# A change to a kernel

A Trainium2 kernel in raw Bass. Each change is traced through the code before it is run; then its result is given, and at the end why.

## The inputs

From the reference program:

~~~python
kernel_name = 'mk_lm_tower_d1_tok_ids768_r4_78b94b'
~~~

The reference program's inputs, by name, type and shape:

~~~text
x: int32 [16, 128]
mask_BS_i1_0: int32 [16, 128]
L0_tok_word_emb: float32 [50257, 192]
L0_tok_pos_emb: float32 [512, 192]
L0_tok_type_emb: float32 [2, 192]
L0_tok_ln_gamma: float32 [192]
L0_tok_ln_beta: float32 [192]
L0_attn_w_qkv: float32 [576, 192]
L0_attn_w_proj: float32 [192, 192]
L0_attn_b_proj: float32 [192]
L0_ffn_Wsc: float32 [192, 4]
L0_ffn_bsc: float32 [4]
L0_ffn_W1c: float32 [4, 192, 768]
L0_ffn_b1c: float32 [4, 768]
L0_ffn_W2c: float32 [4, 768, 192]
L0_ffn_b2c: float32 [4, 192]
L0_ffn_Wsu: float32 [192, 4]
L0_ffn_bsu: float32 [4]
L0_ffn_W1u: float32 [4, 192, 768]
L0_ffn_b1u: float32 [4, 768]
L0_ffn_W2u: float32 [4, 768, 192]
L0_ffn_b2u: float32 [4, 192]
~~~

## The kernel

This version passes the check below. Parts that the changes do not touch are left out, as marked.

~~~python
from contextlib import ExitStack
import concourse.bass as bass
from concourse import mybir
F32 = mybir.dt.float32
F16 = mybir.dt.float16
BF16 = mybir.dt.bfloat16
I32 = mybir.dt.int32
ALU = mybir.AluOpType
ACT = mybir.ActivationFunctionType
AX = mybir.AxisListType.X
ds = bass.ds
P = 128
SEQS = 16
NT = SEQS
N = NT * P
D = 192
D2 = D - P
DX = 2 * P
HEADS = 12
HD = D // HEADS
RG = 4
CH = HEADS // RG
QC = CH * P
F = 768
FC = F // P
E = 4
# ... lines 27 to 29 left out
TT = TC + TU
EPS = 1e-5
XS = 2.0 ** 11
QS = 2.0 ** 4
VS = 2.0 ** -3
GS = 2.0 ** 6
UN = 1.0 / (XS * XS)
SCORE = HD ** -0.5 / (QS * QS)
TIE = 2.0 ** -28
WE = 2 * F + FC * D
def upto(engine, semaphore, count):
    if not isinstance(count, int) or count > 0:
        engine.wait_ge(semaphore, count)
def alone(engine, passed):
    engine.sem_inc(passed, 1)
def within(i, n):
    return not isinstance(i, int) or 0 <= i < n
def build(nc, ids, types, word, pos, type_emb, gamma, beta, wqkvp, b_proj,
          wr, br, wexp, b1, b2, xrows, prow_dram, out):
    with ExitStack() as ctx:
        def sb(name, shape, dt):
            return ctx.enter_context(nc.sbuf_tensor(name, shape, dt))
        def sem(name):
            return ctx.enter_context(nc.semaphore(name))
        ident = sb("ident", [P, P], F32)
        before = sb("before", [P, P], F16)
        ones = sb("ones", [P, P], F16)
        low_rows = sb("low_rows", [P, 1], F32)
        low_heads_i = sb("low_heads_i", [P, 1], I32)
        low_heads = sb("low_heads", [P, 1], F32)
        minus_half = sb("minus_half", [P, 1], F32)
        iota_s = sb("iota_s", [P, P], F32)
# ... lines 62 to 68 stand in the diff
        ty = sb("ty", [P, 2, D], F32)
# ... lines 70 to 72 left out
        wr_sb = sb("wr_sb", [P, 2, 2 * E], F32)
# ... lines 74 to 76 left out
        AC = 2 * QC + D + D
        w_hi = sb("w_hi", [P, AC], F16)
        w_lo = sb("w_lo", [P, AC], F16)
        w_mix = sb("w_mix", [P, AC], F16)
        w_tmp = sb("w_tmp", [P, AC], F16)
# ... lines 82 to 87 stand in the diff
        h = sb("h", [P, 2, D], F32)
        hb = sb("hb", [P, 4, D], F32)
        stats = sb("stats", [P, 3, 6], F32)
        mv = sb("mv", [P, 3, 2], F32)
        vare = sb("vare", [P, 3, 1], F32)
        rstd = sb("rstd", [P, 3, 1], F32)
        xn = sb("xn", [P, 2, DX], F32)
        att = sb("att", [P, DX], F32)
        t_hi = sb("t_hi", [P, 2 * DX], F16)
        t_lo = sb("t_lo", [P, 2 * DX], F16)
# ... lines 98 to 101 left out
        v_sb = sb("v_sb", [P, 2, HEADS, HD + 1], F32)
        rawmax = sb("rawmax", [P, RG, CH], F32)
        negmax = sb("negmax", [P, RG, CH], F32)
# ... lines 105 to 113 stand in the diff
        lg = sb("lg", [P, R2, E], F32)
# ... lines 115 to 123 left out
        scale = sb("scale", [P, R2], F32)
# ... lines 125 to 150 left out
        st = stage[:, :, :].rearrange("p a n -> p (a n)")
# ... lines 152 to 158 left out
        experts = sb("experts", [1, TT], I32)
        idx_in = sb("idx_in", [P, TT], I32)
        idx_out = sb("idx_out", [P, TT], I32)
        slot_scale = sb("slot_scale", [P, TT], F32)
        now_in = sb("now_in", [P, 2, 1], I32)
# ... lines 164 to 170 stand in the diff
        xg_lo = hs[:, F + 3 * DX:F + 4 * DX].bitcast(F16).rearrange("p (a d) -> p a d", a=2)
        yb = hs[:, F + 4 * DX:F + 4 * DX + D]
        y = hs[:, F + 4 * DX + D:F + 4 * DX + 3 * D].rearrange("p (a d) -> p a d", a=2)
        bank = ctx.enter_context(nc.psum_tensor("bank", [P, 8, 512], F32))
        T_BANK, Q_BANK = 6, 7
        s_ids, s_small, s_wqkv, s_biases = sem("s_ids"), sem("s_small"), sem("s_wqkv"), sem("s_biases")
        s_exp = [sem("s_exp0"), sem("s_exp1")]
        s_word = sem("s_word")
        s_out0, s_x = sem("s_out0"), sem("s_x")
        s_pm_st, s_pm_ld = sem("s_pm_st"), sem("s_pm_ld")
        s_gather, s_scatter = sem("s_gather"), sem("s_scatter")
        s_const, s_pconst, s_types, s_pt = sem("s_const"), sem("s_pconst"), sem("s_types"), sem("s_pt")
        s_dconst = sem("s_dconst")
        s_whi, s_wsplit, s_ehi, s_esplit = sem("s_whi"), sem("s_wsplit"), sem("s_ehi"), sem("s_esplit")
        s_warm = sem("s_warm")
        s_past_dve, s_past_pool, s_past_sp = sem("s_past_dve"), sem("s_past_pool"), sem("s_past_sp")
        s_tsel, s_e0, s_e = sem("s_tsel"), sem("s_e0"), sem("s_e")
# ... lines 188 to 190 left out
        s_rs = [sem(f"s_rs{n}") for n in range(3)]
        s_h1, s_hg, s_h, s_hb, s_xn = sem("s_h1"), sem("s_hg"), sem("s_h"), sem("s_hb"), sem("s_xn")
        s_T, s_Thi, s_Tlo = sem("s_T"), sem("s_Thi"), sem("s_Tlo")
        s_Q, s_K, s_VY = sem("s_Q"), sem("s_K"), sem("s_VY")
        s_qlow, s_q, s_khi, s_klo = sem("s_qlow"), sem("s_q"), sem("s_khi"), sem("s_klo")
        s_v, s_h2 = sem("s_v"), sem("s_h2")
        s_S = [sem(f"s_S{r}") for r in range(RG)]
        s_max, s_nmax = sem("s_max"), sem("s_nmax")
        s_P = [sem(f"s_P{r}") for r in range(RG)]
        s_PT = [sem(f"s_PT{r}") for r in range(RG)]
        s_PTe = [sem(f"s_PTe{r}") for r in range(RG)]
        s_O, s_rd, s_att = sem("s_O"), sem("s_rd"), sem("s_att")
        s_xn2 = sem("s_xn2")
        s_X2, s_x2t, s_L, s_lg = sem("s_X2"), sem("s_x2t"), sem("s_L"), sem("s_lg")
# ... lines 205 to 207 left out
        s_route = sem("s_route")
        s_pmc, s_pmT, s_pmt = sem("s_pmc"), sem("s_pmT"), sem("s_pmt")
        s_less, s_cnt = sem("s_less"), sem("s_cnt")
        s_now_in, s_now_out = sem("s_now_in"), sem("s_now_out")
# ... lines 212 to 214 left out
        s_ghi, s_glo = sem("s_ghi"), sem("s_glo")
# ... lines 216 to 233 stand in the diff
                    if t in (0, TC):
                        engine.wait_ge(s_route, 1 + (t == TC))
                    first = max(t - 1, 0)
# ... lines 237 to 254 left out
                one(t)
# ... lines 256 to 262 stand in the diff
                sp.dma_start(ty[:, n, :], type_emb[n:n + 1, :].broadcast_to([P, D])).then_inc(s_small, 16)
# ... lines 264 to 291 stand in the diff
            sp.dma_start(prow[:, :], prow_dram.unsqueeze(0).broadcast_to([P, N])).then_inc(s_pm_ld, 16)
            sp.wait_ge(s_pm_ld, 16)
# ... lines 294 to 305 stand in the diff
                               base=0, pattern=[[1, P]], channel_multiplier=-1).then_inc(s_const, 1)
            pool.wait_ge(s_const, 3)
            pool.memset(low_rows[P // 2:P, :], XS).then_inc(s_const, 1)
# ... lines 309 to 311 left out
            pool.tensor_tensor(pos_sb[:, :], pos_sb[:, :], ty[:, 0, :], ALU.add).then_inc(s_pt, 1)
            pool.tensor_tensor(ty[:, 1, :], ty[:, 1, :], ty[:, 0, :], ALU.subtract).then_inc(s_pt, 1)
            pool.tensor_copy(types_f[:, :], types_sb[:, :]).then_inc(s_types, 1)
# ... lines 315 to 366 stand in the diff
            pool.iota(iota_t[:, :], pattern=[[1, TC]], base=0, channel_multiplier=0,
                      allow_small_or_imprecise_dtypes=True).then_inc(s_const, 1)
            pool.iota(token1[:, :], pattern=[[P, NT]], base=1, channel_multiplier=1,
                      allow_small_or_imprecise_dtypes=True).then_inc(s_const, 1)
# ... lines 371 to 376 stand in the diff
                if within(g, TT):
                    if isinstance(g, int) and g in (0, TC):
# ... lines 379 to 385 stand in the diff
                        out=xg[:, par, :], out_offset=None, in_=xrows,
                        in_offset=bass.IndirectOffsetOnAxis(ap=now_in[:, par, :], axis=0)).then_inc(s_gather, 16)
                o, opar = t - 2, par
                if within(o, TT):
# ... lines 390 to 394 left out
                    pool.indirect_dma_start(
                        out=out, out_offset=bass.IndirectOffsetOnAxis(ap=now_out[:, opar, :], axis=0),
                        in_=y[:, opar, :], in_offset=None, bounds_check=N - 1, oob_is_err=False,
                        compute_op=ALU.add).then_inc(s_scatter, 16)
            slot_steps(pool, tiles, {})
            pool.wait_ge(s_scatter, 16 * TT)
        @block.scalar
# ... lines 402 to 423 stand in the diff
                                                   bias=negmax[:, r, c:c + 1], scale=SCORE)
                        ins.then_inc(s_P[r], 1)
                def evac_pt(r):
                    if within(i, NT):
                        act_e.wait_ge(s_PT[r], i + 1)
# ... lines 429 to 443 stand in the diff
                    act_e.activation(q_low[:, :], bank[:, Q_BANK, 0:QC], ACT.Copy,
                                     scale=low_heads[:, :]).then_inc(s_qlow, 1)
# ... lines 446 to 458 stand in the diff
            act_e.wait_ge(s_pmT, 1)
            act_e.activation(pmt[:, :], bank[0:NT, 2, 0:P], ACT.Copy).then_inc(s_pmt, 1)
            act_e.activation(q_low[0:1, 0:1], ident[0:1, 0:1], ACT.Gelu).then_inc(s_warm, 1)
# ... lines 462 to 480 left out
        def _(dve):
            stt = dve.scalar_tensor_tensor
            dve.wait_ge(s_const, 5)
            dve.tensor_scalar(low_heads_i[:, :], low_heads_i[:, :], HD, None, ALU.bitwise_and).then_inc(s_r, 1)
            dve.wait_ge(s_r, 1)
            dve.memset(v_sb[:, :, :, HD:HD + 1], 1.0).then_inc(s_v, 1)
# ... lines 487 to 505 stand in the diff
            def body(i, par):
                j, k = i + 2, i + 1
                def maxima(r):
                    if within(i, NT):
                        dve.wait_ge(s_S[r], i + 1)
                        dve.tensor_reduce(rawmax[:, r, :],
                                          bank[:, r, 0:QC].rearrange("p (c k) -> p c k", c=CH),
# ... lines 513 to 549 stand in the diff
                    stt(out=q_sb[:, 1 - par, :], in0=bank[:, Q_BANK, 0:QC], scalar=UN * QS, in1=q_low[:, :],
                        op0=ALU.mult, op1=ALU.subtract).then_inc(s_q, 1)
# ... lines 552 to 602 stand in the diff
                count[0] += 1
                ins.then_inc(s_r, 1)
                dve.wait_ge(s_r, count[0])
            dve.wait_ge(s_lg, NT)
# ... lines 607 to 742 left out
        def _(pe):
            pe.wait_ge(s_const, 5)
            pe.wait_ge(s_wsplit, 2)
            def five(out_ap, terms):
                for n, (lhs, rhs) in enumerate(terms):
                    ins = pe.matmul(out_ap, lhs, rhs, start=(n == 0), stop=(n == 4))
                return ins
# ... lines 750 to 756 stand in the diff
                    for r in range(RG):
                        upto(pe, s_P[r], i)
                        rows = slice(32 * r, 32 * r + 32)
                        for c in range(CH):
                            cols = slice(c * P, (c + 1) * P)
                            pe.matmul(bank[:, r, cols], q_sb[rows, par, cols], k_hi[rows, par, cols],
                                      start=True, stop=False)
# ... lines 764 to 785 stand in the diff
                        for c in range(CH):
                            hi, lo, mix = parts(base + c * P, P)
                            ins = five(bank[:, b, c * P:(c + 1) * P],
# ... lines 789 to 851 stand in the diff
            pe.transpose(bank[0:NT, 2, 0:P], pm_c[:, :], ident[:, :]).then_inc(s_pmT, 1)
# ... lines 853 to 857 left out
            def invert(u):
                n_t = TC if u == 0 else TU
                pe.wait_ge(s_perm, u + 1)
                at = bank[:, 7, 256:256 + 2 * n_t].rearrange("p (a t) -> p a t", a=2)
                for n in range(NT):
                    ins = pe.matmul(at, oh_s[:, n, :], oh_m[:, n, :, 0:n_t], start=(n == 0), stop=(n == NT - 1))
# ... lines 864 to 870 stand in the diff
                if within(t + 1, TT):
# ... lines 872 to 922 left out
def kernel(**inputs):
# ... lines 924 to 928 left out
    laid = {}
# ... lines 930 to 942 left out
    laid["wqkvp"] = halves(np.concatenate(twice + [w[:, 2 * D:], a["L0_attn_w_proj"].T], axis=1))
    wr = np.concatenate([a["L0_ffn_Wsc"], a["L0_ffn_Wsu"]], axis=1)
    laid["wr"] = halves(wr).transpose(1, 0, 2)
# ... lines 946 to 954 stand in the diff
    arrays, args = {}, []
    for name in _ORDER:
        arrays[f"in_{name}"] = np.ascontiguousarray(laid[name])
        args.append(nc.dram_tensor(f"in_{name}", laid[name].shape, mb.dt.from_np(laid[name].dtype),
                                   kind="ExternalInput").ap())
    args.append(nc.dram_tensor("xrows", (N, DX), mb.dt.float32).ap())
# ... lines 961 to 965 left out
~~~

## The check

Each version is built for the chip and then run in the instruction-level simulator with its race detector on. The run must end, and the outputs must be finite and agree with the reference within bounds. A version can fail by a data race, a semaphore race, a deadlock, NaN or inf, wrong values, a read of memory that it has not written, or a refusal by the build. The simulator fills memory that was never written with NaN and refuses most reads of bytes that still belong to an earlier tile.

## Change 1, to the kernel above

~~~diff
--- before.py
+++ after.py
@@ -62,7 +62,7 @@
         iota_t = sb("iota_t", [P, TC], F32)
         token1 = sb("token1", [P, NT], F32)
         tie = sb("tie", [P, 2 * N - P], BF16)
-        ids_sb = sb("ids_sb", [P, NT], I32)
+        ids_sb = sb("ids_sb", [P, NT + 1], I32)
         types_sb = sb("types_sb", [P, NT], I32)
         types_f = sb("types_f", [P, NT], F32)
         pos_sb = sb("pos_sb", [P, D], F32)
@@ -82,6 +82,7 @@
         stage = sb("stage", [P, 2, WE], F32)
         e_hi = sb("e_hi", [P, 2 * E, WE], F16)
         e_lo = sb("e_lo", [P, 2 * E, WE], F16)
+        piece_cols = ((0, 2 * F), (2 * F, WE))
         we = sb("we", [P, 2, D], F32)
         tsel = sb("tsel", [P, D], F32)
         h1 = sb("h1", [P, D], F32)
@@ -105,9 +106,11 @@
         probs = sb("probs", [P, RG, CH, P], F32)
         probs_t = sb("probs_t", [P, RG, CH, P], F32)
         rden = sb("rden", [P, HEADS, 1], F32)
-        h2 = sb("h2", [P, NT, D], F32)
+        HS = F + 4 * DX + 3 * D
+        hs = sb("hs", [P, HS], F32)
+        h2 = hs[:, 0:2 * D].rearrange("p (a d) -> p a d", a=2)
         xn2 = sb("xn2", [P, 2, DX], F32)
-        x2t = sb("x2t", [P, DX], F32)
+        x2t = sb("x2t", [P, 2, P], F32)
         logits = sb("logits", [P, NT, 2 * E], F32)
         R2 = NT * 2
         top = sb("top", [P, R2], F32)
@@ -164,7 +167,6 @@
         now_out = sb("now_out", [P, 2, 1], I32)
         act = st[:, N // 2:N // 2 + 2 * F].rearrange("p (a f) -> p a f", a=2)
         act_hi = st[:, N // 2 + 2 * F:N // 2 + 3 * F].bitcast(F16).rearrange("p (a f) -> p a f", a=2)
-        hs = h2[:, :, :].rearrange("p t d -> p (t d)")
         act_lo = hs[:, 0:F].bitcast(F16).rearrange("p (a f) -> p a f", a=2)
         xg = hs[:, F:F + 2 * DX].rearrange("p (a d) -> p a d", a=2)
         xg_hi = hs[:, F + 2 * DX:F + 3 * DX].bitcast(F16).rearrange("p (a d) -> p a d", a=2)
@@ -216,18 +218,25 @@
         s_Y, s_yb, s_y = sem("s_Y"), sem("s_yb"), sem("s_y")
         N_CONST = 8
         wide = lambda t: t.rearrange("p t d -> p (t d)")
+        all_hi, all_lo = wide(e_hi[:, :, :]), wide(e_lo[:, :, :])
         def steps(engine, body):
-            for i in range(-2, 3):
+            for i in range(-2, 5):
                 body(i, i % 2)
-            with engine.Fori(3, NT - 4, 2) as i:
+            with engine.Fori(5, NT - 4, 2) as i:
                 body(i, 1)
                 body(i + 1, 0)
-            for i in range(NT - 3, NT + 2):
+            for i in range(NT - 3, NT + 5):
                 body(i, i % 2)
+        def has_piece(i):
+            return within(i + 2, 4 * E)
+        def piece_at(i, par, tensor):
+            a, b = piece_cols[par]
+            return tensor[:, ds((i + 2 - par) * (WE // 2) + a, b - a)]
         def slot_steps(engine, body, after, looked_up=None):
             def lookup(first, n):
                 return nc.values_load_multi_w_load_instructions(
-                    experts[0:1, ds(first, n)], engines=[looked_up], min_val=0, max_val=2 * E - 1)[1]
+                    experts[0:1, ds(first, n)], engines=[looked_up], min_val=0, max_val=2 * E - 1,
+                    skip_runtime_bounds_check_because="a count of E - 1 comparisons, plus 0 or E")[1]
             def one(t, **kw):
                 e = (None, None)
                 if looked_up and 0 <= t <= TT:
@@ -256,7 +265,7 @@
         block = ctx.enter_context(nc.Block())
         @block.sync
         def _(sp):
-            sp.dma_start(ids_sb[:, :], ids).then_inc(s_ids, 16)
+            sp.dma_start(ids_sb[:, 0:NT], ids).then_inc(s_ids, 16)
             sp.dma_start(types_sb[:, :], types).then_inc(s_small, 16)
             sp.dma_start(pos_sb[:, :], pos).then_inc(s_small, 16)
             for n in range(2):
@@ -264,28 +273,34 @@
             sp.dma_start(gamma_sb[:, :], gamma.broadcast_to([P, D])).then_inc(s_small, 16)
             sp.dma_start(beta_sb[:, :], beta.broadcast_to([P, D])).then_inc(s_small, 16)
             sp.dma_start(bproj_sb[:, :], b_proj.broadcast_to([P, D])).then_inc(s_small, 16)
-            sp.dma_start(stage[:, 0, 0:AC], wqkvp[0]).then_inc(s_wqkv, 16)
-            sp.dma_start(stage[:, 1, 0:AC], wqkvp[1]).then_inc(s_wqkv, 16)
+            sp.dma_start(st[:, 0:AC], wqkvp[0]).then_inc(s_wqkv, 16)
+            sp.dma_start(st[:, AC:2 * AC], wqkvp[1]).then_inc(s_wqkv, 16)
             sp.dma_start(wr_sb[:, :, :], wr).then_inc(s_biases, 16)
             sp.dma_start(br_sb[:, :], br.broadcast_to([P, 2 * E])).then_inc(s_biases, 16)
             sp.dma_start(b1_sb[:, :, :], b1).then_inc(s_biases, 16)
             sp.dma_start(wide(b2_sb[:, :, :]), b2.broadcast_to([P, 2 * E * D])).then_inc(s_biases, 16)
-            for e in range(2 * E):
-                upto(sp, s_wsplit, 2)
-                upto(sp, s_esplit, e - 1)
-                sp.dma_start(stage[:, e % 2, :], wexp[e]).then_inc(s_exp[e % 2], 16)
-            def store(b):
-                sp.wait_ge(s_h2, b + 1)
-                alone(sp, s_past_sp)
-                sp.dma_start(out[ds(b * P, P), :], wide(h2[:, ds(b, 1), :])).then_inc(s_out0, 16)
-                sp.wait_ge(s_xn2, 2 * b + 2)
-                alone(sp, s_past_sp)
-                upto(sp, s_x, 16 * b)
-                alone(sp, s_past_sp)
-                sp.dma_start(xrows[ds(b * P, P), :], wide(xn2[:, ds(b % 2, 1), :])).then_inc(s_x, 16)
-            store(0)
-            with sp.Fori(1, NT) as b:
-                store(b)
+            def load_piece(i, par):
+                a, b = piece_cols[par]
+                sp.dma_start(stage[:, 1, a:b], piece_at(i, par, wexp)).then_inc(s_exp[par], 16)
+            load_piece(-2, 0)
+            def body(i, par):
+                if has_piece(i + 1):
+                    upto(sp, s_esplit, i + 2)
+                    alone(sp, s_past_sp)
+                    load_piece(i + 1, 1 - par)
+                if within(i - 2, NT):
+                    b = i - 2
+                    sp.wait_ge(s_h2, b + 1)
+                    alone(sp, s_past_sp)
+                    upto(sp, s_out0, 16 * b)
+                    alone(sp, s_past_sp)
+                    sp.dma_start(out[ds(b * P, P), :], h2[:, par, :]).then_inc(s_out0, 16)
+                    sp.wait_ge(s_xn2, 2 * b + 2)
+                    alone(sp, s_past_sp)
+                    upto(sp, s_x, 16 * b)
+                    alone(sp, s_past_sp)
+                    sp.dma_start(xrows[ds(b * P, P), :], xn2[:, par, :]).then_inc(s_x, 16)
+            steps(sp, body)
             sp.wait_ge(s_pmt, 1)
             sp.dma_start(prow_dram.rearrange("(i p) -> i p", p=P), pmt[:, :]).then_inc(s_pm_st, 16)
             sp.wait_ge(s_pm_st, 16)
@@ -294,12 +309,13 @@
         @block.gpsimd
         def _(pool):
             pool.wait_ge(s_ids, 16)
+            pool.memset(ids_sb[:, NT:], 0).then_inc(s_pconst, 1)
             pool.memset(minus_half[:, :], -0.5).then_inc(s_const, 1)
             pool.memset(ident[:, :], 0.0).then_inc(s_pconst, 1)
             pool.memset(ones[:, :], 1.0).then_inc(s_pconst, 1)
             pool.memset(tie[:, :], 0.0).then_inc(s_pconst, 1)
             pool.memset(low_rows[:, :], 0.0).then_inc(s_pconst, 1)
-            pool.wait_ge(s_pconst, 4)
+            pool.wait_ge(s_pconst, 5)
             pool.affine_select(out=ident[:, :], in_=ident[:, :], compare_op=ALU.not_equal, fill=1.0,
                                base=0, pattern=[[-1, P]], channel_multiplier=1).then_inc(s_const, 1)
             pool.affine_select(out=before[:, :], in_=ones[:, :], compare_op=ALU.is_gt, fill=0.0,
@@ -315,52 +331,72 @@
             pool.wait_ge(s_const, 1)
             pool.wait_ge(s_pt, 2)
             pool.wait_ge(s_types, 1)
-            def embed_ahead(j, par):
-                if isinstance(j, int) and j >= NT:
-                    return
-                upto(pool, s_word, j * 16)
-                upto(pool, s_e, j - 1)
+            def gather_word(j, par):
                 pool.tensor_copy(now_in[:, par, :], ids_sb[:, ds(j, 1)]).then_inc(s_now_in, 1)
                 pool.wait_ge(s_now_in, j + 1)
                 alone(pool, s_past_pool)
                 pool.indirect_dma_start(
                     out=we[:, par, :], out_offset=None, in_=word,
                     in_offset=bass.IndirectOffsetOnAxis(ap=now_in[:, par, :], axis=0)).then_inc(s_word, 16)
+            def embed(j, par):
+                upto(pool, s_e, j)
+                pool.tensor_tensor(tsel[:, :], ty[:, 1, :], types_f[:, ds(j, 1)].broadcast_to([P, D]),
+                                   ALU.mult).then_inc(s_tsel, 1)
+                pool.wait_ge(s_word, 16 * (j + 1))
+                pool.tensor_tensor(we[:, par, :], we[:, par, :], pos_sb[:, :], ALU.add).then_inc(s_e0, 1)
+                pool.wait_ge(s_tsel, j + 1)
+                pool.wait_ge(s_e0, j + 1)
+                pool.tensor_tensor(we[:, par, :], we[:, par, :], tsel[:, :], ALU.add).then_inc(s_e, 1)
             def rstd_of(n, count):
                 pool.wait_ge(s_mv[n], count)
                 alone(pool, s_past_pool)
                 pool.tensor_scalar(vare[:, n, :], mv[:, n, 1:2], EPS, None, ALU.add).then_inc(s_ve[n], 1)
                 pool.wait_ge(s_ve[n], count)
                 pool.tensor_tensor(rstd[:, n, :], vare[:, n, :], minus_half[:, :], ALU.pow).then_inc(s_rs[n], 1)
-            embed_ahead(0, 0)
+            def centred(to, source, n, count, done):
+                pool.wait_ge(s_rs[n], count)
+                alone(pool, s_past_pool)
+                for lo, hi, at in ((0, D, 0), (P, D, D)):
+                    pool.tensor_scalar(to[:, at:at + hi - lo], source(lo, hi), mv[:, n, 0:1], rstd[:, n, :],
+                                       ALU.subtract, ALU.mult).then_inc(done, 1)
+            gather_word(0, 0)
+            embed(0, 0)
+            gather_word(1, 1)
             def body(i, par):
                 j = i + 2
                 if within(j, NT):
-                    upto(pool, s_e, j)
-                    pool.wait_ge(s_word, 16 * (j + 1))
-                    pool.tensor_tensor(tsel[:, :], ty[:, 1, :], types_f[:, ds(j, 1)].broadcast_to([P, D]),
-                                       ALU.mult).then_inc(s_tsel, 1)
-                    pool.tensor_tensor(we[:, par, :], we[:, par, :], pos_sb[:, :], ALU.add).then_inc(s_e0, 1)
-                    pool.wait_ge(s_tsel, j + 1)
-                    pool.wait_ge(s_e0, j + 1)
-                    pool.tensor_tensor(we[:, par, :], we[:, par, :], tsel[:, :], ALU.add).then_inc(s_e, 1)
-                    if within(j + 1, NT) and not (isinstance(j, int) and j + 1 >= NT):
-                        upto(pool, s_h1, j)
-                        embed_ahead(j + 1, 1 - par)
                     rstd_of(0, j + 1)
+                    pool.wait_ge(s_rs[0], j + 1)
+                    upto(pool, s_hg, j)
+                    alone(pool, s_past_pool)
+                    pool.tensor_scalar(h1[:, :], we[:, par, :], mv[:, 0, 0:1], rstd[:, 0, :], ALU.subtract,
+                                       ALU.mult).then_inc(s_h1, 1)
                     pool.wait_ge(s_h1, j + 1)
-                    upto(pool, s_hb, j)
+                    upto(pool, s_hb, j - 1)
                     upto(pool, s_xn, 2 * (j - 1))
                     pool.tensor_tensor(h[:, par, :], h1[:, :], gamma_sb[:, :], ALU.mult).then_inc(s_hg, 1)
                     pool.wait_ge(s_hg, j + 1)
                     pool.tensor_tensor(h[:, par, :], h[:, par, :], beta_sb[:, :], ALU.add).then_inc(s_h, 1)
+                if within(j + 1, NT):
+                    embed(j + 1, 1 - par)
+                if within(j + 2, NT + 1):
+                    gather_word(j + 2, par)
+                if within(j, NT):
+                    rstd_of(1, j + 1)
+                    upto(pool, s_T, j - 1)
+                    alone(pool, s_past_pool)
+                    centred(xn[:, par, :], lambda lo, hi: h[:, par, lo:hi], 1, j + 1, s_xn)
                     pool.wait_ge(s_h, j + 1)
                     upto(pool, s_h2, j - 3)
                     pool.tensor_tensor(wide(hb[:, ds(j % 4, 1), :]), h[:, par, :], bproj_sb[:, :],
                                        ALU.add).then_inc(s_hb, 1)
-                    rstd_of(1, j + 1)
-                if within(i - 1, NT):
-                    rstd_of(2, i)
+                if within(i - 2, NT):
+                    rstd_of(2, i - 1)
+                    upto(pool, s_X2, i - 3)
+                    alone(pool, s_past_pool)
+                    upto(pool, s_x, 16 * (i - 3))
+                    alone(pool, s_past_pool)
+                    centred(xn2[:, par, :], lambda lo, hi: h2[:, par, lo:hi], 2, i - 1, s_xn2)
             steps(pool, body)
             pool.iota(iota_s[:, :], pattern=[[1, P]], base=0, channel_multiplier=0,
                       allow_small_or_imprecise_dtypes=True).then_inc(s_const, 1)
@@ -371,6 +407,7 @@
             pool.affine_select(out=tie[:, :], in_=tie[:, :], compare_op=ALU.is_ge, fill=TIE,
                                base=N - P, pattern=[[-1, 2 * N - P]], channel_multiplier=1).then_inc(s_dconst, 1)
             pool.wait_ge(s_x, 16 * NT)
+            pool.wait_ge(s_word, 16 * (NT + 1))
             pool.wait_ge(s_out0, 16 * NT)
             def tiles(t, par, e, ranks=False):
                 g = t + 2
@@ -379,7 +416,7 @@
                         pool.wait_ge(s_route, 1 + (g == TC))
                     upto(pool, s_gather, 16 * g)
                     pool.tensor_copy(now_in[:, par, :], idx_in[:, ds(g, 1)]).then_inc(s_now_in, 1)
-                    pool.wait_ge(s_now_in, NT + g + 1)
+                    pool.wait_ge(s_now_in, NT + 1 + g + 1)
                     upto(pool, s_XT, g - 1)
                     alone(pool, s_past_pool)
                     pool.indirect_dma_start(
@@ -402,22 +439,15 @@
         def _(act_e):
             act_e.wait_ge(s_wqkv, 32)
             act_e.wait_ge(s_const, 5)
-            act_e.activation(w_hi[:, :], stage[:, 0, 0:AC], ACT.Copy, scale=XS).then_inc(s_whi, 1)
-            act_e.activation(w_tmp[:, :], stage[:, 1, 0:AC], ACT.Copy, scale=low_rows[:, :]).then_inc(s_whi, 1)
-            for e in range(2 * E):
-                act_e.wait_ge(s_exp[e % 2], 16 * (e // 2 + 1))
-                act_e.activation(e_hi[:, e, 0:F], stage[:, e % 2, 0:F], ACT.Copy, scale=XS).then_inc(s_ehi, 1)
-                act_e.activation(e_hi[:, e, F:2 * F], stage[:, e % 2, F:2 * F], ACT.Copy,
-                                 scale=low_rows[:, :]).then_inc(s_ehi, 1)
-                act_e.activation(e_hi[:, e, 2 * F:WE], stage[:, e % 2, 2 * F:WE], ACT.Copy,
-                                 scale=XS).then_inc(s_ehi, 1)
+            act_e.activation(w_hi[:, :], st[:, 0:AC], ACT.Copy, scale=XS).then_inc(s_whi, 1)
+            act_e.activation(w_tmp[:, :], st[:, AC:2 * AC], ACT.Copy, scale=low_rows[:, :]).then_inc(s_whi, 1)
             act_e.activation(q_low[0:1, 0:1], ident[0:1, 0:1], ACT.Exp).then_inc(s_warm, 1)
             act_e.wait_ge(s_warm, 1)
             act_e.wait_ge(s_dconst, 1)
             def body(i, par):
                 def exps(r):
                     if within(i, NT):
-                        act_e.wait_ge(s_nmax, 4 * i + r + 1)
+                        act_e.wait_ge(s_nmax, 2 * i + r // 2 + 1)
                         upto(act_e, s_PT[r], i)
                         for c in range(CH):
                             ins = act_e.activation(probs[:, r, c, :], bank[:, r, c * P:(c + 1) * P], ACT.Exp,
@@ -429,15 +459,17 @@
                         upto(act_e, s_O, i)
                         act_e.activation(probs_t[:, r, :, :].rearrange("p c k -> p (c k)"),
                                          bank[:, 4 + r % 2, 0:QC], ACT.Copy).then_inc(s_PTe[r], 1)
+                if has_piece(i):
+                    act_e.wait_ge(s_exp[par], 8 * (i + 2 - par) + 16)
+                    to, (a, b) = piece_at(i, par, all_hi), piece_cols[par]
+                    if par == 0:
+                        act_e.activation(piece_at(i, par, all_hi)[:, 0:F], stage[:, 1, 0:F], ACT.Copy, scale=XS)
+                        act_e.activation(piece_at(i, par, all_hi)[:, F:2 * F], stage[:, 1, F:2 * F], ACT.Copy,
+                                         scale=low_rows[:, :]).then_inc(s_ehi, 1)
+                    else:
+                        act_e.activation(to, stage[:, 1, a:b], ACT.Copy, scale=XS).then_inc(s_ehi, 1)
                 exps(0)
                 exps(1)
-                if within(i + 1, NT + 2):
-                    n = i + 2
-                    act_e.wait_ge(s_T, n)
-                    upto(act_e, s_VY, n - 1)
-                    lo, hi = (0 if within(i + 1, NT) else DX), (2 * DX if within(i - 1, NT) else DX)
-                    act_e.activation(t_hi[:, lo:hi], bank[:, T_BANK, lo:hi], ACT.Copy, scale=XS).then_inc(s_Thi, 1)
-                exps(2)
                 if within(i + 1, NT):
                     act_e.wait_ge(s_Q, i + 2)
                     upto(act_e, s_q, i + 1)
@@ -446,13 +478,21 @@
                     act_e.wait_ge(s_K, i + 2)
                     act_e.activation(k_hi[:, 1 - par, :], bank[:, T_BANK, 0:QC], ACT.Copy,
                                      scale=UN * QS).then_inc(s_khi, 1)
+                exps(2)
+                evac_pt(0)
+                evac_pt(1)
                 exps(3)
-                evac_pt(0)
                 evac_pt(2)
-                if within(i - 2, NT):
-                    act_e.wait_ge(s_X2, i - 1)
-                    upto(act_e, s_L, i - 2)
-                    act_e.activation(x2t[:, :], bank[:, T_BANK, 0:DX], ACT.Copy).then_inc(s_x2t, 1)
+                evac_pt(3)
+                if within(i - 3, NT):
+                    act_e.wait_ge(s_X2, i - 2)
+                    upto(act_e, s_L, i - 3)
+                    act_e.activation(x2t[:, :, :], bank[:, 4:6, QC:QC + P], ACT.Copy).then_inc(s_x2t, 1)
+                if within(i + 2, NT + 3):
+                    act_e.wait_ge(s_T, i + 3)
+                    upto(act_e, s_VY, i + 2)
+                    lo, hi = (0 if within(i + 2, NT) else DX), (2 * DX if within(i - 1, NT) else DX)
+                    act_e.activation(t_hi[:, lo:hi], bank[:, T_BANK, lo:hi], ACT.Copy, scale=XS).then_inc(s_Thi, 1)
             steps(act_e, body)
             act_e.wait_ge(s_r, 3)
             act_e.activation(ex[:, :, :], lg[:, :, :], ACT.Exp).then_inc(s_ex, 1)
@@ -487,19 +527,18 @@
             dve.wait_ge(s_v, 1)
             dve.tensor_scalar(low_heads[:, :], low_heads_i[:, :], UN * QS / HD, None, ALU.mult).then_inc(s_dconst, 1)
             dve.wait_ge(s_whi, 1)
-            stt(out=w_lo[:, :], in0=stage[:, 0, 0:AC], scalar=XS, in1=w_hi[:, :], op0=ALU.mult,
+            stt(out=w_lo[:, :], in0=st[:, 0:AC], scalar=XS, in1=w_hi[:, :], op0=ALU.mult,
                 op1=ALU.subtract).then_inc(s_wsplit, 1)
             dve.wait_ge(s_whi, 2)
-            stt(out=w_mix[:, :], in0=stage[:, 1, 0:AC], scalar=XS, in1=w_tmp[:, :], op0=ALU.mult,
+            stt(out=w_mix[:, :], in0=st[:, AC:2 * AC], scalar=XS, in1=w_tmp[:, :], op0=ALU.mult,
                 op1=ALU.subtract).then_inc(s_wsplit, 1)
-            for e in range(2 * E):
-                dve.wait_ge(s_ehi, 3 * (e + 1))
-                stt(out=e_lo[:, e, :], in0=stage[:, e % 2, :], scalar=XS, in1=e_hi[:, e, :],
-                    op0=ALU.mult, op1=ALU.subtract).then_inc(s_esplit, 1)
-            def norm_stats(n, source, ready, count):
+            def bn_stats(n, source, ready, count):
                 dve.wait_ge(ready, count)
                 alone(dve, s_past_dve)
                 dve.bn_stats(out=stats[:, n, :], in_=source).then_inc(s_st[n], 1)
+            def bn_aggr(n, count, used, used_count):
+                upto(dve, used, used_count)
+                alone(dve, s_past_dve)
                 dve.wait_ge(s_st[n], count)
                 alone(dve, s_past_dve)
                 dve.bn_aggr(out=mv[:, n, :], in_=stats[:, n, :]).then_inc(s_mv[n], 1)
@@ -513,37 +552,35 @@
                                           AX, ALU.max, negate=True).then_inc(s_max, 1)
                 def scaled(r):
                     if within(i, NT):
-                        dve.wait_ge(s_max, 4 * i + r + 1)
-                        upto(dve, s_P[r], i)
-                        dve.tensor_scalar(negmax[:, r, :], rawmax[:, r, :], SCORE, None,
+                        dve.wait_ge(s_max, 4 * i + r + 2)
+                        upto(dve, s_P[r + 1], i)
+                        dve.tensor_scalar(negmax[:, r:r + 2, :], rawmax[:, r:r + 2, :], SCORE, None,
                                           ALU.mult).then_inc(s_nmax, 1)
-                def evac_pt(r):
-                    if within(i, NT):
-                        dve.wait_ge(s_PT[r], i + 1)
-                        upto(dve, s_O, i)
-                        dve.tensor_copy(probs_t[:, r, :, :].rearrange("p c k -> p (c k)"),
-                                        bank[:, 4 + r % 2, 0:QC]).then_inc(s_PTe[r], 1)
+                if within(j, NT):
+                    bn_stats(0, we[:, par, :], s_e, j + 1)
+                    bn_aggr(0, j + 1, s_h1, j)
+                if within(i - 1, NT):
+                    dve.wait_ge(s_O, i)
+                    o = bank[:, Q_BANK, 0:HEADS * (HD + 1)].rearrange("p (h e) -> p h e", h=HEADS)
+                    dve.reciprocal(rden[:, :, :], o[:, :, HD:HD + 1]).then_inc(s_rd, 1)
+                if within(i - 5, NT):
+                    dve.wait_ge(s_L, i - 4)
+                    dve.tensor_copy(wide(logits[:, ds(i - 5, 1), :]),
+                                    bank[:, Q_BANK, QC:QC + 2 * E]).then_inc(s_lg, 1)
+                if within(i - 1, NT):
+                    dve.wait_ge(s_rd, i)
+                    dve.wait_ge(s_T, i + 2)
+                    for h0, at in ((0, 0), (P // HD, D)):
+                        n = HEADS - h0
+                        dve.tensor_tensor(att[:, at:at + n * HD].rearrange("p (h e) -> p h e", h=n),
+                                          o[:, h0:HEADS, 0:HD], rden[:, h0:HEADS, :].broadcast_to([P, n, HD]),
+                                          ALU.mult).then_inc(s_att, 1)
                 maxima(0)
                 maxima(1)
                 scaled(0)
-                scaled(1)
-                if within(j, NT):
-                    norm_stats(0, we[:, par, :], s_e, j + 1)
-                if within(i + 1, NT + 2):
-                    n = i + 2
-                    dve.wait_ge(s_Thi, n)
-                    lo, hi = (0 if within(i + 1, NT) else DX), (2 * DX if within(i - 1, NT) else DX)
-                    stt(out=t_lo[:, lo:hi], in0=bank[:, T_BANK, lo:hi], scalar=XS, in1=t_hi[:, lo:hi],
-                        op0=ALU.mult, op1=ALU.subtract).then_inc(s_Tlo, 1)
                 maxima(2)
                 maxima(3)
                 scaled(2)
-                scaled(3)
-                if within(j, NT):
-                    dve.wait_ge(s_rs[0], j + 1)
-                    upto(dve, s_hg, j)
-                    dve.tensor_scalar(h1[:, :], we[:, par, :], mv[:, 0, 0:1], rstd[:, 0, :], ALU.subtract,
-                                      ALU.mult).then_inc(s_h1, 1)
                 if within(k, NT):
                     dve.wait_ge(s_qlow, k + 1)
                     upto(dve, s_S[RG - 1], k - 1)
@@ -552,51 +589,36 @@
                     dve.wait_ge(s_khi, k + 1)
                     stt(out=k_lo[:, 1 - par, :], in0=bank[:, T_BANK, 0:QC], scalar=UN * QS,
                         in1=k_hi[:, 1 - par, :], op0=ALU.mult, op1=ALU.subtract).then_inc(s_klo, 1)
-                evac_pt(1)
-                if within(k, NT + 2):
+                if within(j, NT):
+                    bn_stats(1, h[:, par, :], s_h, j + 1)
+                if within(k, NT + 3):
                     dve.wait_ge(s_VY, i + 2)
                 if within(k, NT):
                     upto(dve, s_O, i)
                     dve.tensor_scalar(v_sb[:, 1 - par, :, 0:HD],
                                       bank[:, Q_BANK, 0:D].rearrange("p (h e) -> p h e", h=HEADS),
                                       UN * VS, None, ALU.mult).then_inc(s_v, 1)
-                if within(i - 1, NT):
-                    dve.wait_ge(s_hb, i)
-                    stt(out=wide(h2[:, ds(i - 1, 1), :]), in0=bank[:, Q_BANK, D:2 * D], scalar=UN / VS,
-                        in1=wide(hb[:, ds((i - 1) % 4, 1), :]), op0=ALU.mult, op1=ALU.add).then_inc(s_h2, 1)
-                    norm_stats(2, wide(h2[:, ds(i - 1, 1), :]), s_h2, i)
+                if within(i - 2, NT):
+                    dve.wait_ge(s_hb, i - 1)
+                    upto(dve, s_out0, 16 * (i - 3))
+                    upto(dve, s_xn2, 2 * (i - 3))
+                    stt(out=h2[:, par, :], in0=bank[:, Q_BANK, D:2 * D], scalar=UN / VS,
+                        in1=wide(hb[:, ds((i - 2) % 4, 1), :]), op0=ALU.mult, op1=ALU.add).then_inc(s_h2, 1)
                 if within(j, NT):
-                    norm_stats(1, h[:, par, :], s_h, j + 1)
-                evac_pt(3)
-                if within(i - 1, NT):
-                    dve.wait_ge(s_rs[2], i)
-                    upto(dve, s_X2, i - 2)
-                    upto(dve, s_x, 16 * (i - 2))
-                    for lo, hi, at in ((0, D, 0), (P, D, D)):
-                        dve.tensor_scalar(xn2[:, 1 - par, at:at + hi - lo],
-                                          wide(h2[:, ds(i - 1, 1), lo:hi]), mv[:, 2, 0:1], rstd[:, 2, :],
-                                          ALU.subtract, ALU.mult).then_inc(s_xn2, 1)
-                if within(j, NT):
-                    dve.wait_ge(s_rs[1], j + 1)
-                    upto(dve, s_T, j - 1)
-                    for lo, hi, at in ((0, D, 0), (P, D, D)):
-                        dve.tensor_scalar(xn[:, par, at:at + hi - lo], h[:, par, lo:hi], mv[:, 1, 0:1],
-                                          rstd[:, 1, :], ALU.subtract, ALU.mult).then_inc(s_xn, 1)
+                    bn_aggr(1, j + 1, s_xn, 2 * j)
                 if within(i - 2, NT):
-                    dve.wait_ge(s_L, i - 1)
-                    dve.tensor_copy(wide(logits[:, ds(i - 2, 1), :]),
-                                    bank[:, T_BANK, DX:DX + 2 * E]).then_inc(s_lg, 1)
-                if within(i, NT):
-                    dve.wait_ge(s_O, i + 1)
-                    o = bank[:, Q_BANK, 0:HEADS * (HD + 1)].rearrange("p (h e) -> p h e", h=HEADS)
-                    dve.reciprocal(rden[:, :, :], o[:, :, HD:HD + 1]).then_inc(s_rd, 1)
-                    dve.wait_ge(s_rd, i + 1)
-                    upto(dve, s_T, i + 1)
-                    for h0, at in ((0, 0), (P // HD, D)):
-                        n = HEADS - h0
-                        dve.tensor_tensor(att[:, at:at + n * HD].rearrange("p (h e) -> p h e", h=n),
-                                          o[:, h0:HEADS, 0:HD], rden[:, h0:HEADS, :].broadcast_to([P, n, HD]),
-                                          ALU.mult).then_inc(s_att, 1)
+                    bn_stats(2, h2[:, par, :], s_h2, i - 1)
+                    bn_aggr(2, i - 1, s_xn2, 2 * (i - 2))
+                if has_piece(i):
+                    dve.wait_ge(s_ehi, i + 3)
+                    a, b = piece_cols[par]
+                    stt(out=piece_at(i, par, all_lo), in0=stage[:, 1, a:b], scalar=XS,
+                        in1=piece_at(i, par, all_hi), op0=ALU.mult, op1=ALU.subtract).then_inc(s_esplit, 1)
+                if within(j, NT + 3):
+                    dve.wait_ge(s_Thi, i + 3)
+                    lo, hi = (0 if within(j, NT) else DX), (2 * DX if within(i - 1, NT) else DX)
+                    stt(out=t_lo[:, lo:hi], in0=bank[:, T_BANK, lo:hi], scalar=XS, in1=t_hi[:, lo:hi],
+                        op0=ALU.mult, op1=ALU.subtract).then_inc(s_Tlo, 1)
             steps(dve, body)
             count = [1]
             def own(ins):
@@ -750,7 +772,7 @@
             def parts(col, n):
                 return w_hi[:, col:col + n], w_lo[:, col:col + n], w_mix[:, col:col + n]
             def body(i, par):
-                k = i + 1
+                j, k = i + 2, i + 1
                 if within(i, NT):
                     pe.wait_ge(s_q, i + 1)
                     pe.wait_ge(s_klo, i + 1)
@@ -764,22 +786,10 @@
                             ins = pe.matmul(bank[:, r, cols], q_sb[rows, par, cols], k_lo[rows, par, cols],
                                             start=False, stop=True)
                         ins.then_inc(s_S[r], 1)
-                if within(k, NT + 2):
-                    upto(pe, s_lg, i - 2)
-                    if within(k, NT):
-                        pe.wait_ge(s_xn, 2 * k + 2)
-                        for a in range(2):
-                            ins = pe.transpose(bank[:, T_BANK, a * P:(a + 1) * P],
-                                               xn[:, 1 - par, a * P:(a + 1) * P], ident[:, :])
-                    if within(i - 1, NT):
-                        pe.wait_ge(s_att, 2 * i)
-                        for a in range(2):
-                            ins = pe.transpose(bank[:, T_BANK, DX + a * P:DX + (a + 1) * P],
-                                               att[:, a * P:(a + 1) * P], ident[:, :])
-                    ins.then_inc(s_T, 1)
+                if within(k, NT):
                     pe.wait_ge(s_Tlo, i + 2)
-                if within(k, NT):
                     upto(pe, s_att, 2 * i)
+                    upto(pe, s_lg, i - 4)
                     x0h, x1h = t_hi[:, 0:P], t_hi[:, P:DX]
                     x0l, x1l = t_lo[:, 0:P], t_lo[:, P:DX]
                     for base, b, done in ((0, Q_BANK, s_Q), (QC, T_BANK, s_K)):
@@ -789,63 +799,89 @@
                                        ((hi, x0h), (lo, x0h), (hi, x0l), (mix, x1h), (mix, x1l)))
                         ins.then_inc(done, 1)
                 def transposes(r):
-                    pe.wait_ge(s_P[r], i + 1)
-                    if r < 2:
-                        upto(pe, s_PTe[r + 2], i)
-                    else:
-                        pe.wait_ge(s_PTe[r - 2], i + 1)
-                    for c in range(CH):
-                        ins = pe.transpose(bank[:, 4 + r % 2, c * P:(c + 1) * P], probs[:, r, c, :], ident[:, :])
-                    ins.then_inc(s_PT[r], 1)
+                    if within(i, NT):
+                        pe.wait_ge(s_P[r], i + 1)
+                        if r < 2:
+                            upto(pe, s_PTe[r + 2], i)
+                            upto(pe, s_x2t, i - 3)
+                        else:
+                            pe.wait_ge(s_PTe[r - 2], i + 1)
+                    elif within(i - 3, NT):
+                        pe.wait_ge(s_PTe[r], NT)
+                        upto(pe, s_x2t, i - 3)
+                    if r >= 2 and within(i - 3, NT):
+                        upto(pe, s_xn2, 2 * (i - 2))
+                        a = r - 2
+                        ins = pe.transpose(bank[:, 4 + a, QC:QC + P], xn2[:, 1 - par, a * P:(a + 1) * P], ident[:, :])
+                        if a == 1:
+                            ins.then_inc(s_X2, 1)
+                    if within(i, NT):
+                        for c in range(CH):
+                            ins = pe.transpose(bank[:, 4 + r % 2, c * P:(c + 1) * P], probs[:, r, c, :],
+                                               ident[:, :])
+                        ins.then_inc(s_PT[r], 1)
                 def weighted(r):
-                    pe.wait_ge(s_PTe[r], i + 1)
-                    for c in range(CH):
-                        hd = RG * c + r
-                        ins = pe.matmul(bank[:, Q_BANK, hd * (HD + 1):(hd + 1) * (HD + 1)], probs_t[:, r, c, :],
-                                        v_sb[:, par, hd, :], start=True, stop=True)
-                    return ins
+                    if within(i, NT):
+                        pe.wait_ge(s_PTe[r], i + 1)
+                        for c in range(CH):
+                            hd = RG * c + r
+                            ins = pe.matmul(bank[:, Q_BANK, hd * (HD + 1):(hd + 1) * (HD + 1)],
+                                            probs_t[:, r, c, :], v_sb[:, par, hd, :], start=True, stop=True)
+                        if r == RG - 1:
+                            ins.then_inc(s_O, 1)
                 if within(i, NT):
                     transposes(0)
                     transposes(1)
-                if within(k, NT + 2):
+                if within(k, NT + 3):
                     ins = None
                     if within(k, NT):
                         pe.wait_ge(s_q, k + 1)
                         hi, lo, mix = parts(2 * QC, D)
                         ins = five(bank[:, Q_BANK, 0:D],
                                    ((x0h, hi), (x0h, lo), (x0l, hi), (x1h, mix), (x1l, mix)))
-                    if within(i - 1, NT):
+                    else:
+                        pe.wait_ge(s_Tlo, i + 2)
+                        pe.wait_ge(s_att, 2 * min(i, NT))
+                        pe.wait_ge(s_lg, i - 4)
+                    if within(i - 2, NT):
                         a0h, a1h = t_hi[:, DX:DX + P], t_hi[:, DX + P:]
                         a0l, a1l = t_lo[:, DX:DX + P], t_lo[:, DX + P:]
                         hi, lo, mix = parts(2 * QC + D, D)
                         ins = five(bank[:, Q_BANK, D:2 * D],
                                    ((a0h, hi), (a0h, lo), (a0l, hi), (a1h, mix), (a1l, mix)))
                     ins.then_inc(s_VY, 1)
-                if within(i - 2, NT):
-                    if within(k, NT):
-                        pe.wait_ge(s_klo, k + 1)
-                    upto(pe, s_lg, i - 2)
-                    upto(pe, s_xn2, 2 * (i - 1))
-                    for a in range(2):
-                        ins = pe.transpose(bank[:, T_BANK, a * P:(a + 1) * P],
-                                           xn2[:, par, a * P:(a + 1) * P], ident[:, :])
-                    ins.then_inc(s_X2, 1)
-                if within(i, NT):
-                    pe.wait_ge(s_v, i + 2)
+                if within(i, NT) or within(i - 4, NT):
                     if within(k, NT):
                         pe.wait_ge(s_v, k + 2)
-                    upto(pe, s_h2, i)
-                    weighted(0)
-                    transposes(2)
-                    weighted(1)
-                    transposes(3)
-                    weighted(2)
-                    weighted(3).then_inc(s_O, 1)
-                if within(i - 2, NT):
-                    pe.wait_ge(s_x2t, i - 1)
-                    pe.matmul(bank[:, T_BANK, DX:DX + 2 * E], x2t[:, 0:P], wr_sb[:, 0, :], start=True, stop=False)
-                    pe.matmul(bank[:, T_BANK, DX:DX + 2 * E], x2t[0:D2, P:DX], wr_sb[0:D2, 1, :],
-                              start=False, stop=True).then_inc(s_L, 1)
+                    elif within(i, NT):
+                        pe.wait_ge(s_v, i + 2)
+                    upto(pe, s_h2, min(i - 1, NT) if isinstance(i, int) else i - 1)
+                if within(i - 4, NT):
+                    pe.wait_ge(s_x2t, i - 3)
+                    upto(pe, s_lg, i - 4)
+                    at = bank[:, Q_BANK, QC:QC + 2 * E]
+                    pe.matmul(at, x2t[:, 0, :], wr_sb[:, 0, :], start=True, stop=False)
+                    pe.matmul(at, x2t[0:D2, 1, :], wr_sb[0:D2, 1, :], start=False, stop=True).then_inc(s_L, 1)
+                weighted(0)
+                transposes(2)
+                weighted(1)
+                transposes(3)
+                if within(j, NT + 3):
+                    upto(pe, s_klo, min(i + 2, NT) if isinstance(i, int) else i + 2)
+                    upto(pe, s_Tlo, i + 2)
+                    if within(j, NT):
+                        pe.wait_ge(s_xn, 2 * j + 2)
+                        for a in range(2):
+                            ins = pe.transpose(bank[:, T_BANK, a * P:(a + 1) * P],
+                                               xn[:, par, a * P:(a + 1) * P], ident[:, :])
+                    if within(i - 1, NT):
+                        pe.wait_ge(s_att, 2 * i)
+                        for a in range(2):
+                            ins = pe.transpose(bank[:, T_BANK, DX + a * P:DX + (a + 1) * P],
+                                               att[:, a * P:(a + 1) * P], ident[:, :])
+                    ins.then_inc(s_T, 1)
+                weighted(2)
+                weighted(3)
             pe.wait_ge(s_biases, 16 * 4)
             steps(pe, body)
             pe.wait_ge(s_pmc, 1)
@@ -864,7 +900,7 @@
                 ins.then_inc(s_inv, 1)
             counts(0)
             invert(0)
-            pe.wait_ge(s_esplit, 2 * E)
+            pe.wait_ge(s_esplit, 4 * E)
             pe.wait_ge(s_route, 1)
             pe.wait_ge(s_pmt, 1)
             def tiles(t, par, e, ranks=False):
@@ -946,9 +982,9 @@
     laid["br"] = np.concatenate([a["L0_ffn_bsc"], a["L0_ffn_bsu"]])[None]
     w1 = np.concatenate([a["L0_ffn_W1c"], a["L0_ffn_W1u"]])
     w2 = np.concatenate([a["L0_ffn_W2c"], a["L0_ffn_W2u"]])
-    laid["wexp"] = np.stack([
+    laid["wexp"] = np.concatenate([
         np.concatenate([*halves(w1[e]), w2[e].reshape(FC, P, D).transpose(1, 0, 2).reshape(P, FC * D)], axis=1)
-        for e in range(2 * E)])
+        for e in range(2 * E)], axis=1)
     laid["b1"] = np.concatenate([a["L0_ffn_b1c"], a["L0_ffn_b1u"]]).reshape(2 * E, FC, P).transpose(2, 0, 1)
     laid["b2"] = np.concatenate([a["L0_ffn_b2c"], a["L0_ffn_b2u"]]).reshape(1, 2 * E * D)
     nc = bacc.Bacc("TRN2", target_bir_lowering=False, num_devices=1)
~~~

### Trace

1. Inventory in diff order.
 - `ids_sb` gains a column. `piece_cols` is added. `h2` becomes two slots inside a new `hs` [P, HS]. `x2t` becomes [P, 2, P].
 - `steps` runs -2..4, Fori 5..12, 13..20. `has_piece` and `piece_at` are added, and `lookup` gets a keyword.
 - SP loads wqkvp into `st[:, 0:2*AC]`, streams 16 expert pieces through `stage[:, 1]`, and stores per step (`s_exp`, `s_esplit`, `s_out0`, `s_x`).
 - Pool: a memset, `gather_word`, `embed`, h1, xn and xn2 (`s_word`, `s_now_in`, `s_xn`, `s_xn2`).
 - ACT: pieces, all four `evac_pt`, `x2t` from banks 4 and 5, `t_hi` last.
 - DVE: paired `scaled`, att and logits at the top, splits and `t_lo` last.
 - PE: X2 in banks 4 and 5 at column QC, logits in Q_BANK, T transposes late.
 - `wexp` is laid out as [P, 8*WE].

2. Sizes. QC = 384, AC = 768 + 384 = 1152, WE = 1536 + 1152 = 2688. `st[:, 0:2304]` stays inside stage slot 0, so pieces in slot 1 never meet the attention weights. HS = 768 + 1024 + 576 = 2368, exactly the end of the `y` view. This replaces 3072 columns, so space shrinks.

3. Is the piece indexing right? i=-2, par 0 gives columns 0..1536. i=-1, par 1 gives (1-1)*1344 + 1536 = 1536..2688. i=0 gives 2688. The last, i=13, gives 14*1344 + 1536 = 20352..21504, which is 8*2688. The loop reaches i=12 and loads 13. All are in bounds.

4. Is a piece overwritten early? SP at i loads i+1 over the region of i-1 after `upto(sp, s_esplit, i + 2)`, and piece i-1 is split number i+2. ACT waits `8 * (i + 2 - par) + 16`: 16, 16, 32, 32, matching each parity semaphore. Each semaphore has one load in flight, because the next load waits for the earlier split. The first of the two par-0 activations has no increment. The second, behind it on ACT, has one, and the Trainium skill's PSUM page calls the ScalarE queue strict FIFO, so `s_ehi` covers both. PE's final wait becomes `4 * E` = 16 splits.

5. The gather. In the loop, i=12 gives j+2 = 16, so column 16 of `ids_sb` is read. `pool.memset(ids_sb[:, NT:], 0)` writes it, and `s_pconst` now waits 5. That is 17 gathers; `16 * (NT + 1)` and `NT + 1 + g + 1` both count them. Can two share `s_word`? `embed(j+1)` waits `16 * (j + 2)` before `gather_word(j + 2)`, so only one flies. `we[:, par]` is free by then: pool has passed `s_h1` j+1, and `s_mv[0]` j+1 covers the DVE statistics.

6. Pool chain at i, j=i+2. h1 waits `s_hg` j. h waits `s_hb` j-1 and `s_xn` 2(j-1), both for tile j-2. xn waits `s_T` j-1, the T step at i-2. hb waits `s_h2` j-3 for slot j%4. xn2 for tile i-2 waits `s_X2` i-3 and `s_x` 16(i-3), both for tile i-4 of that parity. `mv` is protected by `bn_aggr` waiting `s_h1` j, `s_xn` 2j and `s_xn2` 2(i-2). These pool operations touch SBUF only, with fp32 pointer scalars.

7. `h2` with two slots. DVE writes tile i-2 after `s_out0` 16(i-3) and `s_xn2` 2(i-3): the store of tile i-4 and its two normalising reads are done. Could the store count be met by a different store? `upto(sp, s_out0, 16 * b)` keeps stores one at a time. The later `act_lo` and `xg` aliases sit behind the pool waits for `s_x` and `s_out0` at 16*NT.

8. T_BANK. T at PE step i carries x of tile i+2 and att of tile i-1; its count is i+3. It waits `s_klo` i+2 and `s_Tlo` i+2. K at step i waits `s_Tlo` i+2, made at step i-1. ACT rewrites `t_hi` after `s_VY` i+2, the last reader in that step. Total T steps: j = 0..18, 19 counts; PE at i=17 asks for 19, which is met. At i=14..16 only the att half is written, and lo = DX in both ACT and DVE.

9. Q_BANK, middle step i=8. Q waits att 16 and `s_lg` 4; DVE copies logits of tile 3 at its own step 8. V/Y waits `s_q` 10. Logit matmuls for tile 4 go to columns 384..392 after `s_v` 11 and `s_h2` 7, so V and Y have been read. The weighted matmuls use 0..204 and leave those columns alone. DVE reads O and the logits at step 9 before PE's next Q, held by att 18 and `s_lg` 5.

10. First trips of Q_BANK: at i=-1 V is written, but no `s_v` wait follows in that step. Does Q at i=0 then collide with DVE's read of V? Q waits `s_Tlo` 2, raised by the `stt` that DVE issues after its V read in step -1; the VectorE queue is strict FIFO. The read is therefore over. At the drain, i=17 waits `s_lg` 13, the copy of tile 12 that L wrote at i=16. At i=19, L waits `s_lg` 15, and DVE's step 20 copies tile 15.

11. Banks 4 and 5. X2 half 0 goes to bank 4 after `s_PTe[0]` i+1, half 1 to bank 5 after `s_PTe[1]` i+1. ACT reads both banks for `x2t` after evac 2 and 3, when PE has finished those transposes. PE's next writes there, `transposes(0)` and `(1)` at i+1, wait `s_x2t` i-2, exactly this count. In the drain, `elif within(i - 3, NT)` waits `s_PTe[r]` 16 and `s_x2t` i-3. `x2t` itself is rewritten after `s_L` i-3, the L of the same PE step, issued before X2.

12. Scores. `scaled(0)` waits max 4i+2 and `s_P[1]`; `scaled(2)` waits 4i+4 and `s_P[3]`. ACT issues exps in order, so the odd semaphore covers the even one. `s_nmax` becomes 2i + r//2 + 1, two increments a step.

13. Deadlock walk at i. DVE top needs PE's s_O and T of i-1 and pool's embed from i-1. PE S and Q/K need only DVE's top and earlier `s_q`, `s_klo`, `s_P` and `t_lo`. ACT exps 0 and 1 need `s_nmax`, then q_low and k_hi need Q/K. DVE q and k follow, PE V/Y follows, then DVE v, h2, `bn_aggr(1)`; pool xn; PE T; ACT `t_hi`; DVE `t_lo`. Pool's hb needs h2 from DVE before `bn_aggr(1)`, already issued. DVE's `bn_aggr(2)` needs pool of i-1. SP's piece load waits only on DVE's previous step. ACT's evac 0 and 1 come before exps(3), and PE's T3 needs both. No cycle appears. First trip: T 1 needs xn 2, from pool after DVE's `bn_aggr(1)`; h is written before that.

14. Open points: the body accepting `skip_runtime_bounds_check_because` is not printed, and the left-out lines may use the changed semaphores. No printed line contradicts either.

15. Weighing: every new reuse has a wait with the right count, on first trips, in the loop and in the drain. The riskiest new access is X2 sharing banks 4 and 5 with the probability transposes; `upto(pe, s_x2t, i - 3)` together with the `s_PTe` waits closes it. The forecast is a pass.

Verdict before the run: it passes the check (chance of passing: 80 in 100).

### Result

The version passed the check.

## Why change 1 passed

A near version failed with a data race:

~~~text
RaceCondition: Single-core race (core 0)
WRITE(now_in) without proper synchronization with prior op READ(now_in) that updates s_word to 272, but this WRITE only waited on s_word >= 256.
Prior Instruction I-754 :  PL DMACopy out=[dt.float32@we_set:[[384, 128], [1, 192]]] in=[dt.float32@in_word_set:[[192, 50257], [1, 192]], dt.int32@now_in_set:[[2, 128], [1, 1]], R[Pool_last_index_752]] queue=qPoolDynamic mode=Copy oob_is_err=True cce_op=AluOpType.bypass single_packet=False ant_dge_precooked=False  update:S[s_word]+=16
Current Instruction I-909 :  PL TensorCopy wait:S[s_route]>=1 out=[dt.int32@now_in_set:[[2, 128], [1, 1]]] in=[dt.int32@idx_in_set:[[34, 128], [1, 1]]]  update:S[s_now_in]++1
~~~

From that version to this one (the hunks that bear on the fault; 5 others are left out):

~~~diff
--- before.py
+++ after.py
@@ -405,4 +408,5 @@
                                base=N - P, pattern=[[-1, 2 * N - P]], channel_multiplier=1).then_inc(s_dconst, 1)
             pool.wait_ge(s_x, 16 * NT)
+            pool.wait_ge(s_word, 16 * (NT + 1))
             pool.wait_ge(s_out0, 16 * NT)
             def tiles(t, par, e, ranks=False):
~~~

The lookahead `if within(j + 2, NT + 1):` issues a 17th word gather, whose row no `embed` consumes. The last embed, `embed(15)`, waits `16 * (j + 1)` = 256, which proves gathers 0 to 15. Gather 16 brings `s_word` to 272 and may still be reading its indices from `now_in` when the expert phase begins. That phase refills the same buffer with `pool.tensor_copy(now_in[:, par, :], idx_in[:, ds(g, 1)])`. Its `upto(pool, s_gather, 16 * g)` counts other DMAs and waits for nothing at g = 0.

`pool.wait_ge(s_word, 16 * (NT + 1))`, 16 × 17 = 272, closes the gap. The near version lacked it, and its message says so: the prior read updates `s_word` to 272 and the write "only waited on s_word >= 256".

The deciding rule comes from the message and the Trainium skill's DMA page: only the full completion count shows that a DMA is done, and being issued from the same queue does not. The 5 other hunks are not printed; the message turns only on `now_in` and the count of `s_word`.

On a chip. No chip run of this version is shown, and a pass in the simulator leaves that open.

The trace in hindsight. The forecast was right. Step 5 holds the deciding line: it counts 17 gathers and quotes `16 * (NT + 1)`. It tests sharing of `s_word` and reuse of `we`, but never asks who next writes `now_in` after the last gather, so the closest risk is met by a count alone. Step 15 instead names banks 4 and 5 as the riskiest access; its waits recount correctly. Step 14 leaves the body accepting `skip_runtime_bounds_check_because` and the left-out users of changed semaphores open; the pass settles both for the check.

To carry over. When a lookahead loop issues one more DMA than its consumers wait for, find the next writer of every buffer that the extra DMA reads or writes, its index buffer included, and check for a wait on the full count in front of it.
